# A change to a kernel

A Trainium2 kernel in raw Bass. Each change is traced through the code before it is run; then its result is given, and at the end why.

## The inputs

The reference program's inputs, by name, type and shape:

~~~text
L0_attn_x: float32 [8, 512, 256]
L0_attn_Wq: float32 [256, 256]
L0_attn_Wk: float32 [256, 256]
L0_attn_Wv: float32 [256, 256]
L0_ffn_gate_w: float32 [16, 256]
L0_ffn_w1: float32 [16, 256, 1024]
L0_ffn_w2: float32 [16, 1024, 256]
L1_attn_in_proj_w: float32 [1024, 256]
L1_attn_conv1d_w: float32 [512, 4]
L1_attn_conv1d_b: float32 [512]
L1_attn_x_proj_w: float32 [48, 512]
L1_attn_dt_proj_w: float32 [512, 16]
L1_attn_dt_proj_b: float32 [512]
L1_attn_A_log: float32 [512, 16]
L1_attn_D_param: float32 [512]
L1_attn_out_proj_w: float32 [256, 512]
L1_ffn_weight: float32 [256, 256]
L1_ffn_bias: float32 [256]
~~~

## The kernel

This version passes the check below. Parts that the changes do not touch are left out, as marked.

~~~python
from contextlib import ExitStack
import concourse.bass as bass
from concourse import mybir
F32 = mybir.dt.float32
BF16 = mybir.dt.bfloat16
I32 = mybir.dt.int32
U32 = mybir.dt.uint32
ALU = mybir.AluOpType
ACT = mybir.ActivationFunctionType
AX = mybir.AxisListType
P = 128
BATCH, SEQ, DM = 8, 512, 256
TT = SEQ // P
NT = BATCH * TT
KD = DM // P
HEADS, HD = 16, 16
GH = 4
GROUPS = HEADS // GH
VW = 32
EXPERTS, HID = 16, 1024
HC = HID // P
CAP = int(1.25 * BATCH * SEQ / EXPERTS)
SLOTS = EXPERTS * CAP
SLOT_TILES = [(0, P), (P, P), (2 * P, CAP - 2 * P)]
DI = 512
DC = DI // P
NS = 16
DTR = 16
TAPS = 4
NG = 4
EPS = 1e-5
SCALE = HD ** -0.5
QB = 32
NBLK = DM // QB
GRID_MAX = 7.5
K_PARTS = [0, 1, 2, 0, 1, 0]
Q_PARTS = [0, 0, 0, 1, 1, 2]
STACK = HD * len(K_PARTS)
MROWS = 3
def route_block(nc, io, sb):
    with ExitStack() as ctx:
        def buf(name, shape, dt=F32):
            return ctx.enter_context(nc.sbuf_tensor(name, shape, dt))
        def sem(name):
            return ctx.enter_context(nc.semaphore(name))
# ... lines 46 to 68 left out
        xt_ps = ctx.enter_context(nc.psum_tensor("xt_ps1", [P, KD, SEQ], F32))
        lg_ps = ctx.enter_context(nc.psum_tensor("lg_ps", [P, TT, EXPERTS], F32))
        cum_ps = ctx.enter_context(nc.psum_tensor("cum_ps", [P, NT, EXPERTS], F32))
        tot_ps = ctx.enter_context(nc.psum_tensor("tot_ps", [P, NT, EXPERTS], F32))
# ... lines 73 to 91 left out
        with nc.Block() as block:
            @block.sync
            def _(sp):
# ... lines 95 to 103 left out
                for r in range(0, SLOTS, rows):
                    sp.dma_start(io["dispatch"][r:r + rows, :].rearrange("(p r) d -> p (r d)", p=P),
                                 zeros[:, :]).then_inc(zero_filled, 16)
                sp.dma_start(io["expert_out"][SLOTS:SLOTS + P, :], zeros[:, 0:DM]).then_inc(zero_filled, 16)
                sp.wait_ge(zero_filled, 16 * (SLOTS // rows + 1))
            @block.vector
            def _(dve):
                nc.vector.memset(ones[:, :], 1.0)
                nc.vector.memset(zero_nt[:, :], 0.0)
                nc.vector.memset(power[:, :], -0.5).then_inc(pow_set, 1)
                dve.wait_ge(x_loaded, 16 * BATCH)
                with dve.Fori(0, BATCH) as b:
                    dve.drain()
# ... lines 117 to 126 left out
                with dve.Fori(0, BATCH) as b:
# ... lines 128 to 133 left out
                    n.then_inc(xn_ready, 1)
                dve.wait_ge(logits_copied, BATCH)
                nc.vector.tensor_reduce(top[:, :], logits[:, :, :], AX.X, ALU.max)
                dve.drain()
# ... lines 138 to 179 left out
            def _(pool):
# ... lines 181 to 185 left out
                pool.wait_ge(slots_ready, 1)
                pool.wait_ge(xn_kept, BATCH + 1)
                pool.wait_ge(zero_filled, 16 * (SLOTS // (zeros.shape[1] // DM * P) + 1))
                for t in range(NT):
# ... lines 190 to 194 left out
            def _(act):
                act.sem_inc(xt_copied, 1)
                act.sem_inc(xn_kept, 1)
                with act.Fori(0, BATCH) as b:
                    act.wait_ge(xn_ready, b + 1)
                    nc.scalar.activation(sb["xn"][:, bass.ds(b * TT, TT), :], xn_cur[:, :, :], ACT.Copy).then_inc(xn_kept, 1)
# ... lines 201 to 208 left out
            def _(pe):
                pe.wait_ge(const_loaded, 64)
                with pe.Fori(0, BATCH) as b:
                    pe.wait_ge(xn_ready, b + 1)
                    for k in range(KD):
# ... lines 214 to 229 left out
def attend_block(nc, io, sb):
    with ExitStack() as ctx:
        def buf(name, shape, dt=F32):
            return ctx.enter_context(nc.sbuf_tensor(name, shape, dt))
        def sem(name):
            return ctx.enter_context(nc.semaphore(name))
# ... lines 236 to 241 left out
        rope_c = buf("rope_c", [P, 2, SEQ])
        parts = buf("parts", [P, 3, 4, SEQ], BF16)
        q_st = buf("q_st", [P, HEADS, SEQ], BF16)
        k_st = buf("k_st", [P, HEADS, SEQ], BF16)
        v = buf("v", [P, TT, HEADS, VW])
        m = buf("m", [P, 2, TT, GH])
        nil = buf("nil", [P, TT, GH])
# ... lines 249 to 256 left out
        w1 = buf("w1", [P, 2, KD, HID])
        w2 = buf("w2", [P, 2, HC, DM])
        rows = buf("rows", [P, 2, len(SLOT_TILES), DM])
        rows_t = buf("rows_t", [P, KD, CAP])
        hid = buf("hid", [P, HC, CAP])
        e_out = buf("e_out", [P, 2, len(SLOT_TILES), DM])
        rope_s = e_out[:, :, :, :].rearrange("p i j d -> p (i j d)")[:, 0:2 * SEQ].rearrange("p (u t) -> p u t", t=SEQ)
        ps = ctx.enter_context(nc.psum_tensor("ps2", [P, 8, SEQ], F32))
        const_loaded = sem("const_loaded2")
        set_up = sem("set_up2")
        xn_copied = sem("xn_copied2")
        xt_done = sem("xt_done2")
        xt_copied = sem("xt_copied2")
        qk_done = sem("qk_done")
        rope_done = sem("rope_done")
        parts_ready = sem("parts_ready")
        parts_stored = sem("parts_stored")
        stacked = sem("stacked")
        v_done = sem("v_done")
        v_copied = sem("v_copied")
        s_done = sem("s_done")
        s_reduced = sem("s_reduced")
        m_split = sem("m_split")
        m_turned = sem("m_turned")
        m_row_ready = sem("m_row_ready")
        m_stored = sem("m_stored")
        m_placed = sem("m_placed")
        st_done = sem("st_done")
        prob_ready = sem("prob_ready")
        pv_done = sem("pv_done")
        o_copied = sem("o_copied")
# ... lines 288 to 295 left out
        hid_done = sem("hid_done")
        hid_ready = sem("hid_ready")
        e_done = sem("e_done")
        e_copied = sem("e_copied")
        e_stored = sem("e_stored")
        ST = [0, 2]
        S0 = 4
        PV = 6
        TURN = 7
        V0 = 2
        ROWS = [0, 0]
        HIDE = [2, 2]
        E_OUT = [(4, 5), (6, 3)]
        STEPS = 2 * TT
        ALL = GROUPS * STEPS
        LOOK = 15
        PB = 5
        PVS = ALL // 2
        PROJECT_AT = [21, 22, 24, 25]
        NEXT = 18
        TURN_AT = [(g + 1) * STEPS - LOOK + 2 for g in range(1, GROUPS)]
        TILES = len(SLOT_TILES)
        with nc.Block() as block:
            @block.sync
            def _(sp):
                sp.dma_start(attn_w[:, :, :], io["attn_w"].rearrange("(k p) c -> p k c", p=P)).then_inc(const_loaded, 16)
                sp.dma_start(cos[:, :], io["cos"]).then_inc(const_loaded, 16)
                sp.dma_start(sin[:, :], io["sin"]).then_inc(const_loaded, 16)
                sp.sem_inc(x1_stored, 16)
                def load_expert(i, e):
                    sp.dma_start(w1[:, i, :, :], io["w1"][e].rearrange("(k p) h -> p k h", p=P)).then_inc(w_loaded[i], 16)
                    sp.dma_start(w2[:, i, :, :], io["w2"][e].rearrange("(k p) d -> p k d", p=P)).then_inc(w_loaded[i], 16)
                    for j, (s0, n) in enumerate(SLOT_TILES):
                        sp.dma_start(rows[0:n, i, j, :], io["dispatch"][bass.ds(e * CAP + s0, n), :]).then_inc(w_loaded[i], 16)
                def sequence(b, more):
                    sp.wait_ge(parts_ready, b * 2 + 2)
                    for part in range(3):
                        sp.dma_start(io["parts"][part].rearrange("u p t -> p u t"), parts[:, part, :, :]).then_inc(parts_stored, 16)
                    sp.wait_ge(v_done, b * 2 + 2)
                    sp.wait_ge(parts_stored, b * 48 + 48)
                    for st, u0, order in ((q_st, 0, Q_PARTS), (k_st, 2, K_PARTS)):
                        for j, part in enumerate(order):
                            sp.dma_start(st[j * HD:(j + 1) * HD, :, :],
                                         io["parts"][part, u0:u0 + 2].rearrange("u (h d) t -> d (u h) t", d=HD)).then_inc(stacked, 16)
                    sp.wait_ge(x1_ready, b + 1)
                    sp.wait_ge(x1_stored, b * 16 + 16)
                    sp.dma_start(x_res[:, :, :], io["x"][b].rearrange("(t p) c -> p t c", p=P)).then_inc(x_loaded, 16)
                    for i in range(2):
                        for j, (s0, n) in enumerate(SLOT_TILES):
                            sp.wait_ge(e_copied, (2 * b + i) * TILES + j + 1)
                            sp.dma_start(io["expert_out"][bass.ds((2 * b + i) * CAP + s0, n), :], e_out[0:n, i, j, :]).then_inc(e_stored, 16)
                        sp.wait_ge(e_stored, (2 * b + i + 1) * TILES * 16)
                        if more:
                            load_expert(i, 2 * b + 2 + i)
                        if i == 0:
                            place_maxima(b, 0)
                    for g in range(1, GROUPS):
                        place_maxima(b, g)
                    sp.wait_ge(x1_ready, b + 2)
                    sp.dma_start(io["x1"][b], att[:, :, :]).then_inc(x1_stored, 16)
                def place_maxima(b, g):
                    sp.wait_ge(m_row_ready, b * GROUPS + g + 1)
                    sp.dma_start(io["maxima"], m_row[:, :]).then_inc(m_stored, 16)
                    sp.wait_ge(m_stored, (b * GROUPS + g + 1) * 16)
                    sp.dma_start(q_st[STACK:STACK + MROWS, g * GH:(g + 1) * GH, :],
                                 io["maxima"].rearrange("(r h) t -> r h t", h=GH)).then_inc(m_placed, 16)
                for i in range(2):
                    load_expert(i, i)
                with sp.Fori(0, BATCH - 1) as b:
                    sequence(b, True)
                sequence(BATCH - 1, False)
                sp.wait_ge(x1_stored, BATCH * 16 + 16)
                sp.wait_ge(e_stored, EXPERTS * TILES * 16)
            @block.gpsimd
            def _(pool):
                nc.gpsimd.memset(v[:, :, :, HD:VW], 0.0)
                pool.drain()
                nc.gpsimd.memset(v[:, :, :, HD:HD + 1], 1.0)
                pool.drain()
                nc.gpsimd.memset(k_st[STACK:P, :, :], -1.0)
                pool.drain()
                nc.gpsimd.memset(nil[:, :, :], 0.0)
# ... lines 378 to 380 left out
                nc.gpsimd.memset(sb["pick"][:, :, :], 0.0)
                for part in range(3):
                    pool.drain()
                    nc.gpsimd.affine_select(out=sb["pick"][:, :, :], in_=sb["pick"][:, :, :], compare_op=ALU.not_equal, fill=1.0,
                                            base=-part * 2 * NS, pattern=[[-1, 2 * NS], [0, P]], channel_multiplier=1)
                pool.drain()
                pool.sem_inc(x1_ready, 1)
                with pool.Fori(0, BATCH) as b:
                    for g in range(GROUPS):
                        pool.wait_ge(s_reduced, 2 * (b * ALL + (g + 1) * STEPS))
                        pool.wait_ge(m_turned, b * GROUPS + g + 1)
                        top = m[:, g % 2, :, :]
# ... lines 393 to 407 left out
            def _(act):
                def copy_turned(b):
                    for k in range(KD):
                        act.wait_ge(xt_done, b * KD + k + 1)
                        nc.scalar.activation(xn_t[:, k, :], ps[:, S0 + k, :], ACT.Copy).then_inc(xt_copied, 1)
                copy_turned(0)
                with act.Fori(0, BATCH) as b:
                    for i in range(2):
                        act.wait_ge(v_done, b * 2 + i + 1)
                        nc.scalar.activation(v[:, 2 * i:2 * i + 2, :, 0:HD],
                                             ps[:, V0 + i, :].rearrange("p (t h d) -> p t h d", t=2, d=HD), ACT.Copy).then_inc(v_copied, 1)
                    for i in range(2):
                        for k in range(KD):
                            act.wait_ge(rows_turned, (2 * b + i) * KD + k + 1)
                            nc.scalar.activation(rows_t[:, k, :], ps[:, ROWS[i] + k, 0:CAP], ACT.Copy).then_inc(rows_copied, 1)
                        for h in range(HC):
                            act.wait_ge(hid_done, (2 * b + i) * HC + h + 1)
                            nc.scalar.activation(hid[:, h, :], ps[:, HIDE[i] + h % 2, 0:CAP], ACT.Relu).then_inc(hid_ready, 1)
                    def take_maxima(g):
                        act.wait_ge(m_turned, b * GROUPS + g + 2)
                        if g:
                            act.wait_ge(m_stored, (b * GROUPS + g) * 16)
                        nc.scalar.activation(m_row[:, :], ps[0:MROWS * GH, TURN, :], ACT.Copy).then_inc(m_row_ready, 1)
                    def take_values(g):
                        act.wait_ge(pv_done, b * PVS + (g + 1) * TT)
                        nc.scalar.activation(o_sb[:, :], ps[:, PV, :], ACT.Copy).then_inc(o_copied, 1)
                    take_maxima(0)
                    for n in range(ALL):
                        act.wait_ge(st_done, b * ALL + n + 1)
                        if n >= PB:
                            act.wait_ge(pv_done, b * PVS + (n - PB) // 2 + 1)
                        nc.scalar.activation(prob[:, n % PB, :, :], ps[:, ST[n % 2]:ST[n % 2] + 2, :], ACT.Exp,
                                             scale=SCALE).then_inc(prob_ready, 1)
                        if n > 2 and n % STEPS == 2:
                            take_values(n // STEPS - 1)
                        if n == NEXT + 1:
                            copy_turned(b + 1)
# ... lines 445 to 448 left out
            def _(dve):
                dve.sem_inc(o_scaled, 1)
                dve.wait_ge(const_loaded, 48)
                def rope(b, side):
                    for i in range(2):
                        u = 2 * side + i
                        dve.wait_ge(qk_done, b * 4 + u + 1)
                        nc.vector.tensor_tensor(rope_c[:, i, :], ps[:, S0 + u % 2, :], cos[:, :], ALU.mult)
                        nc.vector.stream_shuffle(rope_s[:, i, :], ps[:, S0 + u % 2, :], [c ^ 1 for c in range(32)]).then_inc(rope_done, 1)
                    dve.drain()
                    nc.vector.tensor_tensor(rope_s[:, :, :], rope_s[:, :, :], sin[:, :].unsqueeze(1).broadcast_to([P, 2, SEQ]), ALU.mult)
                    dve.drain()
                    nc.vector.tensor_tensor(rope_c[:, :, :], rope_c[:, :, :], rope_s[:, :, :], ALU.add)
                    dve.drain()
                    hi, mid, lo = (parts[:, p, 2 * side:2 * side + 2, :] for p in range(3))
                    nc.vector.tensor_copy(hi, rope_c[:, :, :])
                    dve.drain()
                    nc.vector.tensor_tensor(rope_s[:, :, :], rope_c[:, :, :], hi, ALU.subtract)
                    dve.drain()
                    nc.vector.tensor_copy(mid, rope_s[:, :, :])
                    dve.drain()
                    nc.vector.tensor_tensor(lo, rope_s[:, :, :], mid, ALU.subtract).then_inc(parts_ready, 1)
                    dve.drain()
                rope(0, 0)
                rope(0, 1)
                with dve.Fori(0, BATCH) as b:
                    def take_expert(i):
                        for j, (s0, n) in enumerate(SLOT_TILES):
                            if j % 2 == 0:
                                dve.wait_ge(e_done, (2 * b + i) * 2 + j // 2 + 2)
                            nc.vector.tensor_copy(e_out[0:n, i, j, :], ps[0:n, E_OUT[i][j // 2], (j % 2) * DM:(j % 2) * DM + DM]).then_inc(e_copied, 1)
                    def finish(g):
                        dve.wait_ge(o_turned, b * GROUPS + g + 1)
                        o = ps[:, TURN, :].rearrange("p (t h d) -> p t h d", t=TT, d=VW)
                        nc.vector.reciprocal(inv[:, :, :], o[:, :, :, HD])
                        dve.drain()
                        for t in range(TT):
                            r = nc.vector.tensor_tensor(
                                att[:, t, g * GH * HD:(g + 1) * GH * HD].rearrange("p (h d) -> p h d", d=HD),
                                o[:, t, :, 0:HD], inv[:, t, :].unsqueeze(2).broadcast_to([P, GH, HD]), ALU.mult)
                        r.then_inc(o_scaled, 1)
                        dve.drain()
                    take_expert(0)
                    for n in range(ALL):
                        g, s = n // STEPS, n % STEPS
                        qt, pair = s // 2, s % 2
                        if s == 0 and g >= 2:
                            dve.wait_ge(m_split, b * GROUPS + g - 1)
                        for i in range(2):
                            dve.wait_ge(s_done, 2 * (b * ALL + n) + i + 1)
                            nc.vector.tensor_reduce(m[:, g % 2, qt, 2 * pair + i:2 * pair + i + 1], ps[:, S0 + i, :], AX.X,
                                                    ALU.max).then_inc(s_reduced, 1)
                        if n == LOOK - 1:
                            take_expert(1)
                        if n == 3 * STEPS + 1:
                            finish(0)
                    finish(1)
                    rope(b + 1, 0)
                    finish(2)
                    finish(3)
                    rope(b + 1, 1)
            @block.tensor
            def _(pe):
                pe.wait_ge(const_loaded, 48)
                pe.sem_inc(e_done, 1)
                pe.sem_inc(m_turned, 1)
                pe.wait_ge(set_up, 1)
                def turn_tokens(b):
                    pe.wait_ge(xn_copied, b + 1)
                    for k in range(KD):
                        for t in range(TT):
                            x = nc.tensor.transpose(ps[:, S0 + k, t * P:(t + 1) * P], xn_cur[:, t, k * P:(k + 1) * P],
                                                    sb["ident"][:, :])
                        x.then_inc(xt_done, 1)
                def project(b, u):
                    if u == 0:
                        pe.wait_ge(xt_copied, b * KD + KD)
                    elif u >= 2:
                        pe.wait_ge(rope_done, b * 4 + u - 1)
                    for k in range(KD):
                        x = nc.tensor.matmul(ps[:, S0 + u % 2, :], attn_w[:, k, u * P:(u + 1) * P], xn_t[:, k, :],
                                             start=(k == 0), stop=(k == KD - 1))
                    x.then_inc(qk_done, 1)
                turn_tokens(0)
                for u in range(4):
                    project(0, u)
                with pe.Fori(0, BATCH) as b:
                    for t in range(TT):
                        for k in range(KD):
                            x = nc.tensor.matmul(ps[:, V0 + t // 2, (t % 2) * DM:(t % 2) * DM + DM], xn_t[:, k, t * P:(t + 1) * P],
                                                 attn_w[:, k, 2 * DM:3 * DM], start=(k == 0), stop=(k == KD - 1))
                        if t % 2:
                            x.then_inc(v_done, 1)
                    def turn_rows(i):
                        pe.wait_ge(w_loaded[i], (b + 1) * 16 * (2 + TILES))
                        for k in range(KD):
                            for j, (s0, n) in enumerate(SLOT_TILES):
                                x = nc.tensor.transpose(ps[:, ROWS[i] + k, s0:s0 + n], rows[0:n, i, j, k * P:(k + 1) * P], sb["ident"][0:n, 0:n])
                            x.then_inc(rows_turned, 1)
                    def hide(i, h):
                        if h == 0:
                            pe.wait_ge(rows_copied, (2 * b + i + 1) * KD)
                        if h >= 2:
                            pe.wait_ge(hid_ready, (2 * b + i) * HC + h - 1)
                        for k in range(KD):
                            x = nc.tensor.matmul(ps[:, HIDE[i] + h % 2, 0:CAP], w1[:, i, k, h * P:(h + 1) * P], rows_t[:, k, :],
                                                 start=(k == 0), stop=(k == KD - 1))
                        x.then_inc(hid_done, 1)
                    def expert_out(i, j):
                        if j == 0:
                            pe.wait_ge(hid_ready, (2 * b + i + 1) * HC)
                        s0, n = SLOT_TILES[j]
                        for h in range(HC):
                            x = nc.tensor.matmul(ps[0:n, E_OUT[i][j // 2], (j % 2) * DM:(j % 2) * DM + DM], hid[:, h, s0:s0 + n],
                                                 w2[:, i, h, :], start=(h == 0), stop=(h == HC - 1))
                        if j:
                            x.then_inc(e_done, 1)
                    def scores(n, i):
                        g, s = n // STEPS, n % STEPS
                        qt, pair = s // 2, s % 2
                        if n:
                            pe.wait_ge(s_reduced, 2 * (b * ALL + n) + i - 1)
                        h = g * GH + 2 * pair + i
                        nc.tensor.matmul(ps[:, S0 + i, :], q_st[0:STACK, h, qt * P:(qt + 1) * P], k_st[0:STACK, h, :],
                                         start=True, stop=True).then_inc(s_done, 1)
                    def turn_maxima(g):
                        pe.wait_ge(m_split, b * GROUPS + g + 1)
                        if g == GROUPS - 1:
                            pe.wait_ge(o_scaled, b * GROUPS + 2)
                        for t in range(TT):
                            x = nc.tensor.matmul(ps[0:MROWS * GH, TURN, t * P:(t + 1) * P],
                                                 m_parts[:, t, :, :].rearrange("p r h -> p (r h)"), ident16[:, :],
                                                 start=True, stop=True)
                        x.then_inc(m_turned, 1)
                    def scores_t(n):
                        g, s = n // STEPS, n % STEPS
                        kt, pair = s // 2, s % 2
                        if n >= 2:
                            pe.wait_ge(prob_ready, b * ALL + n - 1)
                        if s == 0:
                            pe.wait_ge(m_placed, (b * GROUPS + g + 1) * 16)
                        for i in range(2):
                            h = g * GH + 2 * pair + i
                            x = nc.tensor.matmul(ps[:, ST[n % 2] + i, :], k_st[0:STACK + MROWS, h, kt * P:(kt + 1) * P],
                                                 q_st[0:STACK + MROWS, h, :], start=True, stop=True)
                        x.then_inc(st_done, 1)
                    def weigh(k):
                        g, kt = k // TT, k % TT
                        pe.wait_ge(prob_ready, b * ALL + 2 * k + 2)
                        if kt == 0 and g:
                            pe.wait_ge(o_copied, b * GROUPS + g)
                        for r in range(GH):
                            x = nc.tensor.matmul(ps[r * VW:(r + 1) * VW, PV, :], v[:, kt, g * GH + r, :],
                                                 prob[:, (2 * k + r // 2) % PB, r % 2, :], start=(kt == 0), stop=(kt == TT - 1))
                        x.then_inc(pv_done, 1)
                    def turn_values(g):
                        pe.wait_ge(o_copied, b * GROUPS + g + 1)
                        pe.wait_ge(m_row_ready, b * GROUPS + min(g + 3, GROUPS))
                        if g:
                            pe.wait_ge(o_scaled, b * GROUPS + g + 1)
                        for t in range(TT):
                            x = nc.tensor.transpose(ps[:, TURN, t * P:(t + 1) * P], o_sb[:, t * P:(t + 1) * P], sb["ident"][:, :])
                        x.then_inc(o_turned, 1)
                    turn_rows(0)
                    pe.wait_ge(v_copied, b * 2 + 2)
                    for h in range(HC):
                        hide(0, h)
                    pe.wait_ge(rope_done, b * 4 + 4)
                    for j in range(TILES):
                        expert_out(0, j)
                    pe.wait_ge(stacked, (b + 1) * 16 * 2 * len(K_PARTS))
                    pe.wait_ge(e_copied, (2 * b + 1) * TILES)
                    for n in range(LOOK):
                        scores(n, 0)
                        scores(n, 1)
                        if n == 0:
                            turn_rows(1)
                        elif n <= HC:
                            hide(1, n - 1)
                        elif n <= HC + TILES:
                            expert_out(1, n - HC - 1)
                        if n == STEPS + 1:
                            turn_maxima(0)
                    pe.wait_ge(e_copied, (2 * b + 2) * TILES)
                    for n in range(ALL):
                        scores_t(n)
                        if n + LOOK < ALL:
                            scores(n + LOOK, 0)
                        if n >= 4 and n % 2 == 0:
                            weigh((n - 4) // 2)
                        g, s = n // STEPS, n % STEPS
                        if g and s == 3:
                            turn_values(g - 1)
                        if n + LOOK < ALL:
                            scores(n + LOOK, 1)
                        if n + 1 in TURN_AT:
                            turn_maxima(TURN_AT.index(n + 1) + 1)
                        if n == NEXT:
                            pe.wait_ge(s_reduced, 2 * ALL * (b + 1))
                            turn_tokens(b + 1)
                        elif n in PROJECT_AT:
                            project(b + 1, PROJECT_AT.index(n))
                    weigh(PVS - 2)
                    weigh(PVS - 1)
                    turn_values(GROUPS - 1)
def mix_block(nc, io, sb):
    with ExitStack() as ctx:
        def buf(name, shape, dt=F32):
            return ctx.enter_context(nc.sbuf_tensor(name, shape, dt))
        def sem(name):
            return ctx.enter_context(nc.semaphore(name))
        in_w = buf("in_w", [P, KD, 2 * DI])
        conv_w = buf("conv_w", [P, DC, TAPS])
# ... lines 662 to 697 left out
        ps = ctx.enter_context(nc.psum_tensor("ps3", [P, 8, SEQ], F32))
        SPREAD, TURN = 4, 6
# ... lines 700 to 745 left out
        CONSTS = 11
        PIECES = NS // NG * DC
        UNITS = PIECES
        HALVES = 2
        def run(eng, step):
            step(0, lambda K, k: k, True, False)
            with eng.Fori(0, (BATCH - 2) // 2) as i:
                step(1, lambda K, k: i * (2 * K) + (K + k), False, False)
                step(0, lambda K, k: i * (2 * K) + (2 * K + k), False, False)
            step(1, lambda K, k: (BATCH - 1) * K + k, False, True)
        def after(at):
            return lambda K, k: at(K, K + k)
        def before(at):
            return lambda K, k: at(K, k - K)
        FIRST = lambda K, k: k
        FINAL = lambda K, k: (BATCH - 1) * K + k
# ... lines 762 to 792 left out
        QUANT_STEPS = 10
        with nc.Block() as block:
            @block.sync
            def _(sp):
# ... lines 797 to 804 left out
                def load(b, src):
                    sp.wait_ge(xn_ready, b(1, 1))
                    sp.wait_ge(res_ready, b(1, 1))
                    sp.dma_start(x2[:, :, :], src).then_inc(x1_loaded, 16)
                def store(b, par, dst):
                    sp.wait_ge(out_ready, b(HALVES, HALVES))
                    sp.dma_start(dst.rearrange("(t p) c -> p t c", p=P), res[:, par, :, :]).then_inc(out_stored, 16)
# ... lines 812 to 821 left out
                for b in range(2 * pairs, BATCH):
                    store(at(b), b % 2, io["out"][b])
                    if b + 3 < BATCH:
                        load(at(b + 2), io["x1"][b + 3])
                sp.wait_ge(out_stored, BATCH * 16)
            @block.gpsimd
            def _(pool):
                def gather(f, first):
                    if not first:
                        pool.wait_ge(x2_ready, f(1, 0))
                    nc.gpsimd.tensor_copy(slot_cur[:, :], sb["slot"][:, bass.ds(f(TT, 0), TT)])
                    nc.gpsimd.tensor_copy(gate_cur[:, :], sb["gate"][:, bass.ds(f(TT, 0), TT)]).then_inc(slot_ready, 1)
                    pool.drain()
                    for t in range(TT):
                        nc.gpsimd.indirect_dma_start(e_rows[:, t, :], None, io["expert_out"],
                                                     bass.IndirectOffsetOnAxis(slot_cur[:, t:t + 1].bitcast(U32), 0)).then_inc(e_gathered, 16)
                def root(f):
                    pool.wait_ge(var_ready, f(1, 1))
                    nc.gpsimd.tensor_tensor(rstd[:, :], rstd[:, :], neg_half[:, :], ALU.pow).then_inc(rstd_ready, 1)
                def add_bias(f, par, stored):
                    if stored:
                        pool.wait_ge(out_stored, f(16, -16))
                    pool.wait_ge(x2_ready, f(1, 1))
                    nc.gpsimd.tensor_tensor(res[:, par, :, :], x2[:, :, :], bias[:, :].unsqueeze(1).broadcast_to([P, TT, DM]),
                                            ALU.add).then_inc(res_ready, 1)
                def scale_input(f, par):
                    pool.wait_ge(delta_ready, f(1, 1))
                    nc.gpsimd.tensor_tensor(du[:, par, :, :], delta[:, par, :, :], u[:, :, :], ALU.mult)
                    pool.drain()
# ... lines 851 to 895 left out
                def copy_turned(f, par):
                    for k in range(KD):
                        act.wait_ge(xt_done, f(KD, k + 1))
                        nc.scalar.activation(xn_t[:, par, k, :], ps[:, TURN + k, :], ACT.Copy).then_inc(xt_copied, 1)
                def take_x(f, c):
                    act.wait_ge(in_done, f(DC, c + 1))
                    bank = ps[:, TURN + c % 2, :]
                    nc.scalar.activation(x_pad[:, c, TAPS - 1:], bank, ACT.Copy)
                    nc.scalar.activation(u[:, c, :], bank, ACT.Identity, scale=conv_w[:, c, TAPS - 1:TAPS],
                                         bias=conv_b[:, c, :]).then_inc(in_taken, 1)
                def silu_u(f):
                    act.wait_ge(conv_done, f(DC, DC))
                    nc.scalar.activation(u[:, :, :], u[:, :, :], ACT.Silu).then_inc(u_ready, 1)
                def copy_dt(f):
                    act.wait_ge(xp_done, f(1, 1))
                    nc.scalar.activation(dt_low[:, :], ps[2 * NS:2 * NS + DTR, TURN, :], ACT.Copy).then_inc(dt_copied, 1)
                def take_dt(f, par, c):
                    act.wait_ge(dt_done, f(DC, c + 1))
                    nc.scalar.activation(delta[:, par, c, :], ps[:, TURN + 1 - c % 2, :], ACT.Identity, bias=dt_b[:, c, :]).then_inc(dt_taken, 1)
                def log_part(par):
                    act.drain()
                    nc.scalar.activation(du[:, par, :, :], delta[:, par, :, :], ACT.Abs)
                    act.drain()
                    nc.scalar.activation(du[:, par, :, :], du[:, par, :, :], ACT.Exp, scale=-1.0)
                    act.drain()
                    nc.scalar.activation(du[:, par, :, :], du[:, par, :, :], ACT.Ln, bias=1.0).then_inc(log_ready, 1)
                def copy_unit(at, n, first):
                    g, i = n // 4, n % 4
                    act.wait_ge(bc_done, at(UNITS, n + 1))
                    if g >= 2 or not first:
                        act.wait_ge(read_ready if i >= 2 else drive_ready, at(PIECES, 4 * (g - 1)))
                    nc.scalar.activation(bc[:, g % 2, i // 2, 2 * (i % 2):2 * (i % 2) + 2, :], ps[:, SPREAD:SPREAD + 2, :],
                                         ACT.Copy).then_inc(bc_ready, 1)
                def copy_quant(at, par):
                    for k in range(KD):
                        act.wait_ge(quant_turned, at(KD, k + 1))
                        nc.scalar.activation(quant_t[:, par, k, :], ps[:, TURN + k, :], ACT.Copy).then_inc(quant_copied, 1)
                def take_z(at, c):
                    act.wait_ge(z_done, at(DC, c + 1))
                    nc.scalar.activation(sz[:, c, :], ps[:, TURN + 1 - c % 2, :], ACT.Copy).then_inc(z_taken, 1)
# ... lines 936 to 992 left out
            def _(dve):
                def add_experts(f):
                    dve.wait_ge(slot_ready, f(1, 1))
                    dve.wait_ge(x1_loaded, f(16, 16))
                    dve.wait_ge(e_gathered, f(TT * 16, TT * 16))
                    for t in range(TT):
                        r = nc.vector.scalar_tensor_tensor(x2[:, t, :], e_rows[:, t, :], gate_cur[:, t:t + 1], x2[:, t, :],
                                                           ALU.mult, ALU.add)
                    r.then_inc(x2_ready, 1)
                    dve.drain()
                    for t in range(TT):
                        nc.vector.bn_stats(stats[:, t, :], x2[:, t, :])
                def variance():
                    dve.drain()
                    for t in range(TT):
                        nc.vector.bn_aggr(moments[:, t, :], stats[:, t, :])
                    dve.drain()
                    nc.vector.tensor_scalar(rstd[:, :], moments[:, :, 1], EPS, None, ALU.add).then_inc(var_ready, 1)
                def normalise(f):
                    dve.wait_ge(rstd_ready, f(1, 1))
                    for t in range(TT):
                        r = nc.vector.tensor_scalar(xn[:, t, :], x2[:, t, :], moments[:, t, 0:1], rstd[:, t:t + 1],
                                                    ALU.subtract, ALU.mult)
                    r.then_inc(xn_ready, 1)
                def convolve(f, c):
                    dve.wait_ge(in_taken, f(DC, c + 1))
                    for k in range(TAPS - 1):
                        if k:
                            dve.drain()
                        r = nc.vector.scalar_tensor_tensor(u[:, c, :], x_pad[:, c, k:k + SEQ], conv_w[:, c, k:k + 1],
                                                           u[:, c, :], ALU.mult, ALU.add)
                    r.then_inc(conv_done, 1)
                def split_bc(f, par):
                    dve.wait_ge(xp_done, f(1, 1))
                    dve.wait_ge(dt_copied, f(1, 1))
                    raw = ps[0:2 * NS, TURN, :]
                    nc.vector.tensor_copy(bc_parts[0:2 * NS, par, :], raw)
                    dve.drain()
                    nc.vector.tensor_tensor(bc_rest, raw, bc_parts[0:2 * NS, par, :], ALU.subtract)
                    dve.drain()
                    nc.vector.tensor_copy(bc_mid[:, :], bc_rest)
                    dve.drain()
                    nc.vector.tensor_copy(bc_parts[2 * NS:4 * NS, par, :], bc_mid[:, :])
                    nc.vector.tensor_tensor(bc_parts[4 * NS:6 * NS, par, :], bc_rest, bc_mid[:, :], ALU.subtract).then_inc(bc_split, 1)
                def softplus(f, par):
                    dve.wait_ge(log_ready, f(1, 1))
                    nc.vector.scalar_tensor_tensor(delta[:, par, :, :], delta[:, par, :, :], 0.0, du[:, par, :, :],
                                                   ALU.max, ALU.add).then_inc(delta_ready, 1)
                def read(at, n):
                    g = n // DC
                    dve.wait_ge(state_ready, at(PIECES, n + 1))
                    if n % DC == 0:
                        dve.wait_ge(bc_ready, at(UNITS, 4 * g + 4))
                    nc.vector.tensor_tensor(work[:, n % 4, :, :], work[:, n % 4, :, :], bc[:, g % 2, 1, :, :], ALU.mult).then_inc(read_ready, 1)
                def gate_y(at, c):
                    dve.wait_ge(summed, at(PIECES, PIECES - DC + c + 1))
                    dve.wait_ge(sz_ready, at(1, 1))
                    nc.vector.tensor_tensor(sz[:, c, :], ps[:, c, :], sz[:, c, :], ALU.mult).then_inc(y_ready, 1)
                def finish(at, par, h):
                    dve.wait_ge(out_done, at(HALVES, h + 1))
                    half = res[:, par, 2 * h:2 * h + 2, :]
                    nc.vector.tensor_tensor(half, half, ps[:, TURN + h, :].rearrange("p (t d) -> p t d", d=DM), ALU.add).then_inc(out_ready, 1)
                def step(par, at, first, last):
                    f, p = after(at), before(at)
# ... lines 1057 to 1122 left out
            def _(pe):
                def turn(src, done):
                    for k in range(KD):
                        for t in range(TT):
                            x = nc.tensor.transpose(ps[:, TURN + k, t * P:(t + 1) * P], src[:, t, k * P:(k + 1) * P], sb["ident"][:, :])
                        x.then_inc(done, 1)
                def in_proj(bank, col, par, done):
                    for k in range(KD):
                        x = nc.tensor.matmul(ps[:, bank, :], in_w[:, k, col:col + P], xn_t[:, par, k, :], start=(k == 0), stop=(k == KD - 1))
                    x.then_inc(done, 1)
                def project_x(f, par, c):
                    if c == 0:
                        pe.wait_ge(xt_copied, f(KD, KD))
                    if c >= 2:
                        pe.wait_ge(in_taken, f(DC, c - 1))
                    in_proj(TURN + c % 2, c * P, par, in_done)
                def project_z(at, par, c):
                    if c >= 2:
                        pe.wait_ge(z_taken, at(DC, c - 1))
                    in_proj(TURN + 1 - c % 2, DI + c * P, par, z_done)
                def project_bc(f):
                    pe.wait_ge(u_ready, f(1, 1))
                    for c in range(DC):
                        x = nc.tensor.matmul(ps[0:2 * NS + DTR, TURN, :], x_w[:, c, :], u[:, c, :], start=(c == 0), stop=(c == DC - 1))
                    x.then_inc(xp_done, 1)
                def project_dt(f):
                    pe.wait_ge(dt_copied, f(1, 1))
                    for c in range(DC):
                        if c == 1:
                            pe.wait_ge(bc_split, f(1, 1))
                        elif c >= 2:
                            pe.wait_ge(dt_taken, f(DC, c - 1))
                        nc.tensor.matmul(ps[:, TURN + 1 - c % 2, :], dt_w[:, c * P:(c + 1) * P], dt_low[:, :],
                                         start=True, stop=True).then_inc(dt_done, 1)
                def spread(at, par, n):
                    g, i = n // 4, n % 4
                    if n == 0:
                        pe.wait_ge(bc_split, at(1, 1))
                    if n or at is not FIRST:
                        pe.wait_ge(bc_ready, at(UNITS, n))
                    for j in range(2):
                        row = (i // 2) * NS + g * NG + 2 * (i % 2) + j
                        x = nc.tensor.matmul(ps[:, SPREAD + j, :], pick[:, row, :], bc_parts[:, par, :], start=True, stop=True)
                    x.then_inc(bc_done, 1)
                def sum_states(at, n):
                    pe.wait_ge(read_ready, at(PIECES, n + 1))
                    for j in range(NG):
                        x = nc.tensor.matmul(ps[:, n % DC, :], sb["ident"][:, :], work[:, n % 4, j, :],
                                             start=False, stop=(n >= PIECES - DC and j == NG - 1))
                    x.then_inc(summed, 1)
                def out_proj(par, t):
                    o = ps[:, TURN + t // 2, (t % 2) * DM:(t % 2) * DM + DM]
                    for c in range(DC):
                        nc.tensor.matmul(o, sz[:, c, t * P:(t + 1) * P], out_w[:, c, :], start=(c == 0), stop=False)
                    for k in range(KD):
                        x = nc.tensor.matmul(o, quant_t[:, par, k, t * P:(t + 1) * P], fw_t[:, k, :], start=False, stop=(k == KD - 1))
                    if t % 2:
                        x.then_inc(out_done, 1)
# ... lines 1181 to 1252 left out
                sum_states(FINAL, PIECES - 1)
                pe.wait_ge(z_taken, BATCH * DC)
                pe.wait_ge(y_ready, BATCH * DC)
                for t in range(TT):
                    out_proj(1, t)
_INS = ["x", "attn_w", "cos", "sin", "gate_t", "w1", "w2", "in_proj_t", "conv_w", "conv_b", "x_proj_t", "dt_proj_t",
        "dt_b", "a_log", "d_param", "out_proj_t", "fw", "fbias", "ident", "tri", "rev"]
def layer_kernel(nc, io):
    io["dispatch"] = nc.dram_tensor("dispatch", (SLOTS, DM), F32, kind="Internal").ap()
    io["expert_out"] = nc.dram_tensor("expert_out", (SLOTS + P, DM), F32, kind="Internal").ap()
    io["parts"] = nc.dram_tensor("qk_parts", (3, 4, P, SEQ), BF16, kind="Internal").ap()
    io["maxima"] = nc.dram_tensor("maxima", (MROWS * GH, SEQ), BF16, kind="Internal").ap()
    io["x1"] = nc.dram_tensor("x1", (BATCH, P, TT, DM), F32, kind="Internal").ap()
    with ExitStack() as ctx:
        sb = {
            "ident": ctx.enter_context(nc.sbuf_tensor("ident_sb", [P, P], F32)),
            "slot": ctx.enter_context(nc.sbuf_tensor("slot_sb", [P, NT], I32)),
            "gate": ctx.enter_context(nc.sbuf_tensor("gate_sb", [P, NT], F32)),
        }
        sb["pick"] = ctx.enter_context(nc.sbuf_tensor("pick_sb", [3 * 2 * NS, 2 * NS, P], BF16))
        with nc.sbuf_tensor("xn_sb", [P, NT + TT, DM], F32) as xn:
# ... lines 1274 to 1277 left out
def layout(inputs):
# ... lines 1279 to 1284 left out
    cos = np.tile(np.repeat(np.cos(ang), 2, axis=-1).T, (P // HD, 1))
    sin = np.tile(np.repeat(np.sin(ang), 2, axis=-1).T, (P // HD, 1))
    sin = sin * np.where(np.arange(P) % 2 == 0, -1.0, 1.0)[:, None]
    chan = lambda a: np.ascontiguousarray(a.reshape(DC, P, -1).transpose(1, 0, 2))
    order = np.concatenate([np.arange(DTR, DTR + 2 * NS), np.arange(DTR)])
    return {
# ... lines 1291 to 1299 left out
        "rev": np.tile(EXPERTS - np.arange(EXPERTS, dtype=np.float32), (P, 1)),
    }
def kernel(**inputs):
    import numpy as np
    import concourse.bacc as bacc
    from concourse.bass_utils import run_bass_kernel_spmd
    nc = bacc.Bacc("TRN2", target_bir_lowering=False, num_devices=1)
    arrays = {f"in_{k}": np.ascontiguousarray(v) for k, v in layout(inputs).items()}
    io = {k: nc.dram_tensor(f"in_{k}", arrays[f"in_{k}"].shape, mybir.dt.from_np(arrays[f"in_{k}"].dtype),
                            kind="ExternalInput").ap() for k in _INS}
    io["out"] = nc.dram_tensor("out_0", (BATCH, SEQ, DM), F32, kind="ExternalOutput").ap()
    layer_kernel(nc, io)
    r = run_bass_kernel_spmd(nc, [arrays], core_ids=[0])
    return r.results[0]["out_0"]
~~~

## The check

Each version is built for the chip and then run in the instruction-level simulator with its race detector on. The run must end, and the outputs must be finite and agree with the reference within bounds. A version can fail by a data race, a semaphore race, a deadlock, NaN or inf, wrong values, a read of memory that it has not written, or a refusal by the build. The simulator fills memory that was never written with NaN and refuses most reads of bytes that still belong to an earlier tile. The race detector takes semaphore waits and drains, with what follows from them, as order. Queue order serves between TensorE's matmuls and transposes, except in the row-tile case below; on another engine it does not order a compute instruction's write after an earlier compute instruction's read, whatever the distance. It also counts as data races, when nothing orders them, two engines on one PSUM bank and 32-partition quadrant, reads included; two matmuls from different row tiles of one tiling mode into one bank and quadrant; and two Pool instructions in which different Q7 cores both read or both write the same 16 partitions, the cores being counted from each operand's start partition. A wait on an engine's compute instruction covers its earlier compute instructions. Most reads of SBUF or PSUM bytes last written under another tensor's name are refused, padding included.

## Change 1, to the kernel above

~~~diff
--- before.py
+++ after.py
@@ -271,7 +271,7 @@
         rope_done = sem("rope_done")
         parts_ready = sem("parts_ready")
         parts_stored = sem("parts_stored")
-        stacked = sem("stacked")
+        stacked = [sem("stacked_a"), sem("stacked_b")]
         v_done = sem("v_done")
         v_copied = sem("v_copied")
         s_done = sem("s_done")
@@ -302,9 +302,9 @@
         S0 = 4
         PV = 6
         TURN = 7
-        V0 = 2
-        ROWS = [0, 0]
-        HIDE = [2, 2]
+        V0 = 0
+        ROWS = [2, 0]
+        HIDE = [0, 2]
         E_OUT = [(4, 5), (6, 3)]
         STEPS = 2 * TT
         ALL = GROUPS * STEPS
@@ -328,15 +328,18 @@
                     for j, (s0, n) in enumerate(SLOT_TILES):
                         sp.dma_start(rows[0:n, i, j, :], io["dispatch"][bass.ds(e * CAP + s0, n), :]).then_inc(w_loaded[i], 16)
                 def sequence(b, more):
-                    sp.wait_ge(parts_ready, b * 2 + 2)
-                    for part in range(3):
-                        sp.dma_start(io["parts"][part].rearrange("u p t -> p u t"), parts[:, part, :, :]).then_inc(parts_stored, 16)
+                    for side in range(2):
+                        sp.wait_ge(parts_ready, b * 2 + side + 1)
+                        for part in range(3):
+                            sp.dma_start(io["parts"][part, 2 * side:2 * side + 2].rearrange("u p t -> p u t"),
+                                         parts[:, part, 2 * side:2 * side + 2, :]).then_inc(parts_stored, 16)
                     sp.wait_ge(v_done, b * 2 + 2)
-                    sp.wait_ge(parts_stored, b * 48 + 48)
-                    for st, u0, order in ((q_st, 0, Q_PARTS), (k_st, 2, K_PARTS)):
-                        for j, part in enumerate(order):
-                            sp.dma_start(st[j * HD:(j + 1) * HD, :, :],
-                                         io["parts"][part, u0:u0 + 2].rearrange("u (h d) t -> d (u h) t", d=HD)).then_inc(stacked, 16)
+                    sp.wait_ge(parts_stored, b * 96 + 96)
+                    for half in range(2):
+                        for st, u, order in ((q_st, half, Q_PARTS), (k_st, 2 + half, K_PARTS)):
+                            for j, part in enumerate(order):
+                                sp.dma_start(st[j * HD:(j + 1) * HD, half * HEADS // 2:(half + 1) * HEADS // 2, :],
+                                             io["parts"][part, u].rearrange("(h d) t -> d h t", d=HD)).then_inc(stacked[half], 16)
                     sp.wait_ge(x1_ready, b + 1)
                     sp.wait_ge(x1_stored, b * 16 + 16)
                     sp.dma_start(x_res[:, :, :], io["x"][b].rearrange("(t p) c -> p t c", p=P)).then_inc(x_loaded, 16)
@@ -500,7 +503,7 @@
                                                     ALU.max).then_inc(s_reduced, 1)
                         if n == LOOK - 1:
                             take_expert(1)
-                        if n == 3 * STEPS + 1:
+                        if n == 3 * STEPS + 2:
                             finish(0)
                     finish(1)
                     rope(b + 1, 0)
@@ -529,16 +532,18 @@
                         x = nc.tensor.matmul(ps[:, S0 + u % 2, :], attn_w[:, k, u * P:(u + 1) * P], xn_t[:, k, :],
                                              start=(k == 0), stop=(k == KD - 1))
                     x.then_inc(qk_done, 1)
-                turn_tokens(0)
-                for u in range(4):
-                    project(0, u)
-                with pe.Fori(0, BATCH) as b:
+                def values():
                     for t in range(TT):
                         for k in range(KD):
                             x = nc.tensor.matmul(ps[:, V0 + t // 2, (t % 2) * DM:(t % 2) * DM + DM], xn_t[:, k, t * P:(t + 1) * P],
                                                  attn_w[:, k, 2 * DM:3 * DM], start=(k == 0), stop=(k == KD - 1))
                         if t % 2:
                             x.then_inc(v_done, 1)
+                turn_tokens(0)
+                for u in range(4):
+                    project(0, u)
+                values()
+                with pe.Fori(0, BATCH) as b:
                     def turn_rows(i):
                         pe.wait_ge(w_loaded[i], (b + 1) * 16 * (2 + TILES))
                         for k in range(KD):
@@ -554,20 +559,22 @@
                             x = nc.tensor.matmul(ps[:, HIDE[i] + h % 2, 0:CAP], w1[:, i, k, h * P:(h + 1) * P], rows_t[:, k, :],
                                                  start=(k == 0), stop=(k == KD - 1))
                         x.then_inc(hid_done, 1)
-                    def expert_out(i, j):
-                        if j == 0:
+                    def expert_out(i, j, hs):
+                        if j == 0 and hs[0] == 0:
                             pe.wait_ge(hid_ready, (2 * b + i + 1) * HC)
                         s0, n = SLOT_TILES[j]
-                        for h in range(HC):
+                        for h in hs:
                             x = nc.tensor.matmul(ps[0:n, E_OUT[i][j // 2], (j % 2) * DM:(j % 2) * DM + DM], hid[:, h, s0:s0 + n],
                                                  w2[:, i, h, :], start=(h == 0), stop=(h == HC - 1))
-                        if j:
+                        if j and h == HC - 1:
                             x.then_inc(e_done, 1)
                     def scores(n, i):
                         g, s = n // STEPS, n % STEPS
                         qt, pair = s // 2, s % 2
                         if n:
                             pe.wait_ge(s_reduced, 2 * (b * ALL + n) + i - 1)
+                        if n == ALL // 2 and i == 0:
+                            pe.wait_ge(stacked[1], (b + 1) * 16 * 2 * len(K_PARTS))
                         h = g * GH + 2 * pair + i
                         nc.tensor.matmul(ps[:, S0 + i, :], q_st[0:STACK, h, qt * P:(qt + 1) * P], k_st[0:STACK, h, :],
                                          start=True, stop=True).then_inc(s_done, 1)
@@ -615,8 +622,8 @@
                         hide(0, h)
                     pe.wait_ge(rope_done, b * 4 + 4)
                     for j in range(TILES):
-                        expert_out(0, j)
-                    pe.wait_ge(stacked, (b + 1) * 16 * 2 * len(K_PARTS))
+                        expert_out(0, j, range(HC))
+                    pe.wait_ge(stacked[0], (b + 1) * 16 * 2 * len(K_PARTS))
                     pe.wait_ge(e_copied, (2 * b + 1) * TILES)
                     for n in range(LOOK):
                         scores(n, 0)
@@ -625,19 +632,21 @@
                             turn_rows(1)
                         elif n <= HC:
                             hide(1, n - 1)
-                        elif n <= HC + TILES:
-                            expert_out(1, n - HC - 1)
+                        elif n <= HC + 2 * TILES:
+                            j, half = (n - HC - 1) // 2, (n - HC - 1) % 2
+                            expert_out(1, j, range(half * HC // 2, (half + 1) * HC // 2))
                         if n == STEPS + 1:
                             turn_maxima(0)
-                    pe.wait_ge(e_copied, (2 * b + 2) * TILES)
                     for n in range(ALL):
+                        if n == 1:
+                            pe.wait_ge(e_copied, (2 * b + 2) * TILES)
                         scores_t(n)
                         if n + LOOK < ALL:
                             scores(n + LOOK, 0)
                         if n >= 4 and n % 2 == 0:
                             weigh((n - 4) // 2)
                         g, s = n // STEPS, n % STEPS
-                        if g and s == 3:
+                        if g and s == 4:
                             turn_values(g - 1)
                         if n + LOOK < ALL:
                             scores(n + LOOK, 1)
@@ -649,6 +658,8 @@
                         elif n in PROJECT_AT:
                             project(b + 1, PROJECT_AT.index(n))
                     weigh(PVS - 2)
+                    pe.wait_ge(prob_ready, b * ALL + ALL - 1)
+                    values()
                     weigh(PVS - 1)
                     turn_values(GROUPS - 1)
 def mix_block(nc, io, sb):
~~~

### Trace

1. Hunks in order.
   - `stacked` becomes two semaphores.
   - V0 2→0, ROWS [2,0], HIDE [0,2]: PSUM banks 0-3.
   - SP: the `parts` stores are split by side (`parts_stored`, 96 per sequence). The stacking DMAs are split by head half.
   - DVE: `finish(0)` moves from n=25 to n=26.
   - PE: `values()` is hoisted. It runs once before the loop, then at each iteration's end.
   - PE: `expert_out` takes `hs`. `scores` waits on `stacked[1]` at n=16. The preamble runs `expert_out(1, ...)` in halves. The `e_copied` wait moves inside n==1.
   - PE: `turn_values` moves to s==4. The tail gains a `prob_ready` wait and `values()`.

2. `stacked` counts. SP issues per half 2 tensors × 6 parts = 12 DMAs, so 192 per sequence on each semaphore. PE waits for `(b + 1) * 16 * 2 * len(K_PARTS)` = 192(b+1): 192 at b=0, 768 at b=3, 1536 at b=7. The next round's increments come only after SP's `v_done` wait, which follows both PE waits in PE order. No wait can be met by later DMAs.

3. Slices. `half * HEADS // 2` gives 0 and 8, so 0:8 and 8:16. The source is `parts[part, u]` with u = half for q and 2+half for k, rearranged to [16, 8, 512]; the destination is 16 partitions × 8 heads × 512. The old `(u h)` put u=1 at heads 8-15, so the mapping is equal. Scores n=0..15 have g=0,1, heads 0-7. n=16..31 use heads 8-15, and `n == ALL // 2 and i == 0` precedes the first of them. `scores(16,0)` is issued at main n=1, long before `scores_t(16)`, so that read is covered too.

4. Parts stores. Side 0 waits for `parts_ready` 2b+1, side 1 for 2b+2. Side 0's DMA reads u 0:2 while `rope(0,1)` writes u 2:4, which is disjoint. Six DMAs give 96, and `b * 96 + 96` is the full total. Can the DRAM `parts` be overwritten while stacking reads of the previous sequence run? Side 0 of b+1 needs `rope(b+1, 0)`, which follows all reductions; `s_done` for n=16 follows PE's `stacked[1]` wait. Ordered, for both halves. The SBUF `parts` reads ended before stacking was issued.

5. q_st and k_st rewrite. SP's protection is `sp.wait_ge(v_done, b * 2 + 2)`. Increments: 2 before the loop, then 2 at each end. For b=1 it needs 4, met by `values()` at the end of iteration 0, issued after `scores_t(31)`. Matmuls complete in program order, so all q_st and k_st reads are done. `weigh(15)`, issued later, reads neither tensor.

6. `weigh(PVS - 1)` now follows `values()` and reads v[:, 3]. Does ACT overwrite v early? `v_done` no longer covers that matmul. `turn_values(3)` needs `o_copied` 4b+4, and only `take_values` increments it. The printed loop calls g=0,1,2, so the fourth, in unprinted lines of ACT's loop body, must exist and waits `pv_done` at b*16+16. It precedes ACT's next trip. For the next trip's v copies this gives order from `weigh(15)`, resting on that forced increment. Prob slots 0 and 1 are kept by it too.

7. Banks 0,1 for `values()`. The last exp there is n=30. `pe.wait_ge(prob_ready, b * ALL + ALL - 1)` means 31 exps, n=0..30. Exp 31 reads banks 2,3. Can the wait hang? Exp 30 needs `pv_done` 16b+13, and `weigh(14)` is already issued. It needs no later PE instruction.

8. xn_t for `values()`. `project(b+1, 0)` at n=21 waited for `xt_copied`. The next overwrite needs `xt_done` from a later `turn_tokens`, which covers these reads. On the final trip tokens are turned for b=8 anyway, so the bytes exist.

9. Preamble banks.
   - `turn_rows(0)` uses 2,3: exp 31 is covered by `weigh(15)` waiting for 32b+32.
   - `hide(0, h)` uses 0,1: `v_copied` 2b+2 precedes it.
   - `turn_rows(1)` uses 0,1: `expert_out(0,0)` waited for `hid_ready` 8(2b+1).
   - `hide(1, h)` uses 2,3: rows of i=0 were copied before `hide(0,0)`.
   - `scores_t(0)` uses 0,1: `hide(1,0)` waited for `rows_copied` (2b+2)·2.

10. Split `expert_out(1)`. n=9..14 gives j,half = 00,01,10,11,20,21, and HC+2·TILES=14 equals the last n. Does anything clear an open group? Between halves PE writes banks 4,5 and, at n=9, bank 7. j=0 closes in bank 6 before j=1 opens there, so `first_mm` clearing the bank's bits is harmless, as the Trainium skill's PSUM page describes. j=2 uses bank 3, after all hid was read. `e_done` fires only with h==7 and j≥1: values 4 and 5 for b=0, i=1, matching DVE's waits (0+1)*2+0+2=4 and 5.

11. Later `e_copied` wait. `scores_t(0)` touches 0,1; `scores(15)` touches 4,5 and needs `s_reduced` 29 then 30, both before `take_expert(1)` on DVE. `scores_t(1)` touches 2,3 and comes after the wait; bank 6 is first weighed at n=4. DVE needs only `e_done`, already issued, so no cycle.

12. `turn_values` at n=12,20,28. TURN_AT is 3,11,19, so maxima turn at n=2,10,18. At n=12 `m_row_ready` must reach 4b+3; the maxima for g=2 were turned at n=10. ACT's later `take_maxima` calls are left out, but the PE instruction feeding each still precedes the wait. Before it, `scores(27,0)` needs `s_reduced` 53, and DVE stops for `finish(0)` only after 54. That is why 26 matches. With n=25 it would have had 52 and blocked; the move avoids this.

13. Remaining cycle checks. `turn_maxima(3)` at 18 needs `o_scaled` 4b+2, from `finish(0)` fed at 12. `project` u=2 at 24 needs `rope` after `finish(1)`, fed at 20. `turn_values(2)` at 28 needs `finish(1)`; `turn_values(3)` needs `finish(2)`, fed at 28. All run forward.

14. o_sb: `take_values(1)` needs `pv_done` 8 (n=18), after the transposes at 12; the next needs 12 (n=26), after 20; the last needs 16, after 28. Covered.

15. e_out and rope_s share bytes. `rope(b+1,0)` follows `finish(1)`, fed at n=20 after `scores_t(16)` waited for `m_placed` of g=2. SP placed that after its `e_stored` wait for i=1. The weight reload also follows the final `e_done`, so w2 reads of the second halves are finished.

16. Weighing: no fault was met. The riskiest access is ACT's next v copy against `weigh(15)`; `act.wait_ge(pv_done, b * PVS + (g + 1) * TT)` closes it. The residual doubt is in the unprinted ACT and Pool lines. The forecast is a pass.

Verdict before the run: it passes the check (chance of passing: 90 in 100).

### Result

The version passed the check.

## Why change 1 passed

A near version failed with a semaphore race:

~~~text
SemaphoreRace: PE (I-1963) waits for semaphore $128 stacked >= 192, which can be met by SP (I-528) (incremented it to 16), SP (I-529) (incremented it to 32), SP (I-530) (incremented it to 48), SP (I-531) (incremented it to 64), SP (I-532) (incremented it to 80), SP (I-533) (incremented it to 96), SP (I-534) (incremented it to 112), SP (I-535) (incremented it to 128), SP (I-536) (incremented it to 144), SP (I-537) (incremented it to 160), SP (I-538) (incremented it to 176), SP (I-539) (incremented it to 192) and also by SP (I-534) (incremented it to 112), SP (I-535) (incremented it to 128), SP (I-536) (incremented it to 144), SP (I-537) (incremented it to 160), SP (I-538) (incremented it to 1 [cut]
~~~

From that version to this one:

~~~diff
--- before.py
+++ after.py
@@ -272,5 +272,5 @@
         parts_ready = sem("parts_ready")
         parts_stored = sem("parts_stored")
-        stacked = sem("stacked")
+        stacked = [sem("stacked_a"), sem("stacked_b")]
         v_done = sem("v_done")
         v_copied = sem("v_copied")
@@ -340,5 +340,5 @@
                             for j, part in enumerate(order):
                                 sp.dma_start(st[j * HD:(j + 1) * HD, half * HEADS // 2:(half + 1) * HEADS // 2, :],
-                                             io["parts"][part, u].rearrange("(h d) t -> d h t", d=HD)).then_inc(stacked, 16)
+                                             io["parts"][part, u].rearrange("(h d) t -> d h t", d=HD)).then_inc(stacked[half], 16)
                     sp.wait_ge(x1_ready, b + 1)
                     sp.wait_ge(x1_stored, b * 16 + 16)
@@ -575,5 +575,5 @@
                             pe.wait_ge(s_reduced, 2 * (b * ALL + n) + i - 1)
                         if n == ALL // 2 and i == 0:
-                            pe.wait_ge(stacked, (2 * b + 2) * 16 * 2 * len(K_PARTS))
+                            pe.wait_ge(stacked[1], (b + 1) * 16 * 2 * len(K_PARTS))
                         h = g * GH + 2 * pair + i
                         nc.tensor.matmul(ps[:, S0 + i, :], q_st[0:STACK, h, qt * P:(qt + 1) * P], k_st[0:STACK, h, :],
@@ -624,5 +624,5 @@
                     for j in range(TILES):
                         expert_out(0, j, range(HC))
-                    pe.wait_ge(stacked, (2 * b + 1) * 16 * 2 * len(K_PARTS))
+                    pe.wait_ge(stacked[0], (b + 1) * 16 * 2 * len(K_PARTS))
                     pe.wait_ge(e_copied, (2 * b + 1) * TILES)
                     for n in range(LOOK):
~~~

The easiest break is the stacking counts. After the `v_done` and `parts_stored` waits, SP issues 24 stacking DMAs per sequence without waiting between them: 12 for heads 0-7, then 12 for heads 8-15. PE needs only the first 12 before `scores(0, 0)`.

The near version put all 24 on one `stacked` and waited at `(2 * b + 1) * 16 * 2 * len(K_PARTS)`, 192 at b=0. Its message says that 192 can be met by I-528 to I-539 and also by a set that starts at I-534. That set leaves out I-528 to I-533, by issue order likely the q_st copies of half 0. The list is cut, so the second-half DMAs that likely complete it are not shown.

`.then_inc(stacked[half], 16)` prevents this. Each semaphore now gets exactly 12 × 16 = 192 per sequence, and `(b + 1) * 16 * 2 * len(K_PARTS)` asks for all of them. SP's next-round increments follow `sp.wait_ge(v_done, b * 2 + 2)`. That value comes from `values()`, which PE issues after both `stacked` waits.

The message states that one wait can be met by different sets of increments, and the check counts that as a semaphore race. The Trainium skill's DMA page gives the reason: DMAs in flight on one semaphore fill each other's counts, so an earlier one may not have landed. Stale q_st or k_st bytes on a chip: not run.

The trace in hindsight. The forecast was right. Step 2 decided it: 12 DMAs per half, 192(b+1) on each semaphore, and `v_done` between rounds. It did not say that the two halves in flight together are why two semaphores are needed; the near version shows that.

The recount in step 12 holds: `scores(27, 0)` needing `s_reduced` 53 against 52 with `finish(0)` at n=25 and 54 at n=26.

Steps 6 and 14 rest on a fourth `take_values` in left-out ACT lines, inferred from `turn_values(GROUPS - 1)`; step 12 rests on left-out `take_maxima` calls. The pass settles both doubts for the simulator.

To carry over. When a batch of DMAs is split so that a consumer starts after the first part, check that each partial wait has its own semaphore, or that the later part is issued only after that wait or after the increments that it counts; a correct running total on a shared semaphore is not enough by itself.
